# A change to a kernel

A Trainium2 kernel in Tile for eight cores. Each change is traced through the code before it is run; then its result is given, and at the end why.

## The inputs

From the reference program:

~~~python
kernel_name = 'mk_conv_preact_d2_conv_nchw128_449385'
~~~

The reference program's inputs, by name, type and shape, before any split over the cores:

~~~text
x: bfloat16 [4, 128, 64, 160]
L0_conv_w1: bfloat16 [128, 128]
L0_conv_b1: bfloat16 [128]
L0_conv_g1: bfloat16 [128]
L0_conv_be1: bfloat16 [128]
L0_conv_m1: bfloat16 [128]
L0_conv_v1: bfloat16 [128]
L0_conv_off_w: bfloat16 [27, 256, 3, 3]
L0_conv_off_b: bfloat16 [27]
L0_conv_dcn_w: bfloat16 [128, 128, 3, 3]
L0_conv_dcn_b: bfloat16 [128]
L0_conv_g2: bfloat16 [128]
L0_conv_be2: bfloat16 [128]
L0_conv_m2: bfloat16 [128]
L0_conv_v2: bfloat16 [128]
L1_conv_kernel_td: bfloat16 [128, 1, 9, 128]
L1_conv_kernel_dt: bfloat16 [128, 1, 9, 128]
L1_conv_kernel_lr: bfloat16 [128, 1, 9, 128]
L1_conv_kernel_rl: bfloat16 [128, 1, 9, 128]
~~~

## The kernel

This version passes the check below.

~~~python
from contextlib import ExitStack
import numpy as np
import ml_dtypes
from concourse import bass, mybir
from concourse.libnrt import (
    TRN2_NUM_CORES_PER_NODE,
    PhysicalAddress,
    get_dma_mask_from_physical,
    logical_to_physical_core_id,
)
from concourse.masks import make_identity
C, H, W = 128, 64, 160
HH = 32
BF = mybir.dt.bfloat16
F32 = mybir.dt.float32
ALU = mybir.AluOpType
ACTF = mybir.ActivationFunctionType
POOL = mybir.EngineType.Pool
ENGS = {mybir.EngineType.PE, mybir.EngineType.DVE, mybir.EngineType.Activation, POOL, mybir.EngineType.SP}
WY, WX = 4, 6
SY, SX = 10, 12
NWR, NWC = 9, 27
CHUNKS = ((88, 160), (32, 88), (0, 32))
GROUPS = ((0, 2), (2, 5), (5, 9))
HP, WP = 38, 164
F = 36 * WP
def input_shard_spec():
    return {"x": (("core_a", "core_b"), None, None, None)}
def slot_x(t):
    return 12 * t
def slot_y(t):
    return 10 * t
def tables():
    ex = np.zeros((128, 128), np.float32)
    ey = np.zeros((128, 128), np.float32)
    em = np.zeros((128, 128), np.float32)
    cst = np.zeros((128, 3), np.float32)
    for t in range(9):
        ky, kx = t // 3 - 1, t % 3 - 1
        for s in range(SX):
            p = slot_x(t) + s
            for j in range(4):
                ex[32 * j + 2 * t + 1, p] = 1
            ex[27 + kx + 1, p] = 1
            cst[p, 0] = 3 - s
        for s in range(SY):
            p = slot_y(t) + s
            for j in range(4):
                ey[32 * j + 2 * t, p] = 1
                em[32 * j + 18 + t, p] = 1
            ey[32 + 27 + ky + 1, p] = 1
            cst[p, 1] = 3 - s
    for c in range(18):
        for j in range(4):
            ex[32 * j + c, 108 + c] = 1
        cst[108 + c, 2] = 1
    pat = np.zeros((128, 2, 2, W), np.float32)
    for d in range(3):
        for par in range(2):
            for r in range(2):
                pat[27 + d, par, r] = (np.arange(W) + d) % 6
                pat[32 + 27 + d, par, r] = (2 * par + r + d) % 4
    grp = np.zeros((128, 128), np.float32)
    for g in range(32):
        grp[4 * g:4 * g + 4, 4 * g:4 * g + 4] = 0.25
    msk = np.zeros((256, 2), np.float32)
    msk[:128, 1] = 1
    msk[128:, 0] = 1
    tb = np.concatenate([ex, ey, em, pat.reshape(128, -1)], 1).astype(ml_dtypes.bfloat16)
    return tb, np.concatenate([grp, cst], 1), msk
def arms(tc):
    for arm in tc.SwitchCoreId([POOL], n=4 * TRN2_NUM_CORES_PER_NODE):
        lg = arm.logical
        base = lg - lg % 8
        phys = [logical_to_physical_core_id(base + r, arm.node_id_4 & 1, trn_type="TRN2") for r in range(8)]
        yield lg % 8, arm.pa.phys, phys
def transfer(ps, pd, taken, n, src, dst, sem):
    free = get_dma_mask_from_physical(ps, pd) & ~taken
    mine = [e for e in range(16) if free >> e & 1][:n]
    assert len(mine) == n
    mask = sum(1 << e for e in mine)
    pa = PhysicalAddress.from_phys(pd)
    return mask, bass.RemoteDMATransfer(
        dma_engine_mask=mask, srcs=[src],
        dsts=[bass.Dst(dst, rid=pa.rid, pnc=pa.pnc, write_sem=sem)], alu_op=bass.HOSTGEN_ALU_COPY)
def gn_scale(nc, pool, psp, ab, grp, mhalf, eps, tag):
    ps = psp.tile([128, 2], F32, name="gnps" + tag)
    nc.tensor.matmul(ps[:], grp, ab[:], start=True, stop=True)
    m = pool.tile([128, 2], F32, name="gnm" + tag)
    nc.vector.tensor_scalar(m[:], ps[:], 1.0, None, ALU.mult)
    v = pool.tile([128, 1], F32, name="gnv" + tag)
    nc.vector.scalar_tensor_tensor(out=v[:], in0=m[:, 0:1], scalar=m[:, 0:1], in1=m[:, 1:2], op0=ALU.mult, op1=ALU.subtract)
    e = pool.tile([128, 1], F32, name="gne" + tag)
    nc.vector.tensor_scalar(e[:], v[:], -1.0, eps, ALU.mult, ALU.add)
    r = pool.tile([128, 1], F32, name="gnr" + tag)
    nc.gpsimd.tensor_tensor(r[:], e[:], mhalf[:], ALU.pow)
    nb = pool.tile([128, 1], F32, name="gnb" + tag)
    nc.vector.scalar_tensor_tensor(out=nb[:], in0=m[:, 0:1], scalar=-1.0, in1=r[:], op0=ALU.mult, op1=ALU.mult)
    return r, nb
def bn_fold(nc, pool, raw, tag, mhalf):
    e = pool.tile([128, 1], F32, name="bne" + tag)
    nc.vector.tensor_scalar(e[:], raw[:, 3:4], 1.0, 1e-5, ALU.mult, ALU.add)
    r = pool.tile([128, 1], F32, name="bnr" + tag)
    nc.gpsimd.tensor_tensor(r[:], e[:], mhalf[:], ALU.pow)
    d = pool.tile([128, 1], F32, name="bnd" + tag)
    nc.vector.tensor_tensor(d[:], raw[:, 4:5], raw[:, 2:3], ALU.subtract)
    yield
    inv = pool.tile([128, 1], F32, name="bni" + tag)
    nc.vector.tensor_tensor(inv[:], r[:], raw[:, 0:1], ALU.mult)
    bias = pool.tile([128, 1], F32, name="bnb" + tag)
    nc.vector.scalar_tensor_tensor(out=bias[:], in0=d[:], scalar=inv[:], in1=raw[:, 1:2], op0=ALU.mult, op1=ALU.add)
    yield inv, bias
def kernel(tc, ins, outs):
    nc = tc.nc
    x, out = ins["x"], outs[0]
    with ExitStack() as whole:
        keep = whole.enter_context(tc.sbuf_pool(name="keep", bufs=1))
        xr = keep.tile([128, H + 10, W], BF, name="xr")
        for a, b in ((0, 8), (8, 16), (16, 32), (32, 48), (48, 64)):
            nc.sync.dma_start(out=xr[:, 4 + a:4 + b, :], in_=x[0, :, a:b, :])
        grp = keep.tile([128, 131], F32, name="grp")
        ident = keep.tile([128, 128], BF, name="ident")
        mhalf = keep.tile([128, 1], F32, name="mhalf")
        st2 = keep.tile([128, 16, 6], F32, name="st2")
        warm = keep.tile([128, 1], F32, name="warm")
        mvs = keep.tile([128, 2], F32, name="mvs")
        mvo = keep.tile([128, 2], F32, name="mvo")
        dummy = keep.tile([128, 1], BF, name="dummy")
        nc.vector.memset(warm[:], 0.0)
        nc.scalar.activation(warm[:], warm[:], ACTF.Sigmoid)
        nc.gpsimd.memset(mhalf[:], -0.5)
        make_identity(nc, ident[:])
        l1 = ExitStack()
        with tc.sbuf_pool(name="l0", bufs=1) as pool, tc.tile_pool(name="hatd", bufs=1, space=bass.MemoryType.DRAM) as dram:
            K = conv_state(tc, ins, pool, dram, xr, st2, grp, ident, mhalf)
            with tc.sbuf_pool(name="smp", bufs=2) as sp:
                smp = Sampler(nc, sp, K, K["xf"])
                prepare(tc, ins, K, smp.sbt[0])
                tcc = whole.enter_context(ExitStack())
                cc = tcc.enter_context(tc.collective(replica_groups=[list(range(8))], shared_outs=[xr[:], mvs[:], dummy[:]], sems=2))
                passed = cc.remote_sem_update_broadcast(cc.sems[1]).ins
                offsets(tc, K, smp)
                conv_out(tc, ins, K, smp)
            far_offsets(tc, K)
            nc.vector.bn_aggr(out=mvo[:], in_=st2[:].rearrange("p a b -> p (a b)"))
            nc.vector.scalar_tensor_tensor(out=mvo[:, 1:2], in0=mvo[:, 0:1], scalar=mvo[:, 0:1], in1=mvo[:, 1:2], op0=ALU.mult, op1=ALU.add)
            for rank, ps, phys in arms(tc):
                h = rank % 2
                half = xr[:, 4 + 32 * h:36 + 32 * h, :]
                m1, t1 = transfer(ps, phys[rank ^ 1], 0, 1, mvo[:], mvs[:], cc.sems[0].sem)
                m2, t2 = transfer(ps, phys[rank ^ 1], m1, 15, half, half, cc.sems[0].sem)
                cc.remote_dma_fused([t2, t1])
            cell = l1.enter_context(tc.sbuf_pool(name="l1", bufs=1, side="right"))
            z = cell.tile([128, W, H + 8], BF, name="z")
            wk = {n: cell.tile([128, 9, 128], BF, name="wk" + n) for n in ("td", "dt", "lr", "rl")}
            with tc.sbuf_pool(name="yp", bufs=1) as yp:
                y = yp.tile([128, H, W + 8], BF, name="y")
                with tc.psum_pool(name="l1g", bufs=2) as pg:
                    for i, n in enumerate(wk):
                        raw = K["xn"][:].rearrange("p a b -> p (a b)")[:, 1152 * i:1152 * i + 1152].rearrange("p (k c) -> p k c", k=9)
                        for a in (0, 5):
                            b = min(9, a + 5)
                            p = pg.tile([128, 5, 128], BF, name="ptk")
                            for k in range(a, b):
                                nc.tensor.transpose(p[:, k - a, :], raw[:, k, :], ident[:])
                            nc.scalar.copy(wk[n][:, a:b, :], p[:, 0:b - a, :])
                    nc.gpsimd.memset(y[:, :, 0:4], 0.0)
                    nc.gpsimd.memset(y[:, :, 164:168], 0.0)
                    nc.gpsimd.memset(z[:, :, 0:4], 0.0)
                    nc.gpsimd.memset(z[:, :, 68:72], 0.0)
                    cc.wait_inc(cc.sems[0], 16, acquire=[xr[:], mvs[:]])
                    cc.wait_inc(cc.sems[1], passed.remote_sem_inc(), acquire=[dummy[:]])
                    tcc.close()
                    ab = cell.tile([128, 2], F32, name="ab2")
                    nc.vector.tensor_scalar(ab[:], mvs[:], 0.5, None, ALU.mult)
                    nc.vector.scalar_tensor_tensor(out=ab[:], in0=mvo[:], scalar=0.5, in1=ab[:], op0=ALU.mult, op1=ALU.add)
                    rs, nb = gn_scale(nc, cell, pg, ab, grp[:, 0:128], mhalf, 1e-5, "2")
                sweep_rows(tc, xr[:, 4:68, :], y, z, wk, rs, nb)
        sweep_columns(tc, out, xr[:, 4:68, :], z, wk, ident)
        l1.close()
def conv_state(tc, ins, pool, dram, xr, st2, grp, ident, mhalf):
    nc = tc.nc
    K = dict(x=ins["x"], half=nc.partition_id() % 2, pool=pool, xr=xr, st2=st2, grp=grp, ident=ident, mhalf=mhalf)
    K["hxd"] = [dram.tile([SX, b - a, 9, 4 * WP], BF, name=f"hxd{j}") for j, (a, b) in enumerate(GROUPS)]
    K["hyd"] = [dram.tile([SY, b - a, 9, 4 * WP], BF, name=f"hyd{j}") for j, (a, b) in enumerate(GROUPS)]
    K["woff"] = pool.tile([128, 18, 32], BF, name="woff")
    K["wd"] = pool.tile([128, 9, 128], BF, name="wd")
    K["w1"] = pool.tile([128, 128], BF, name="w1")
    K["xf"] = pool.tile([128, 42, 168], BF, name="xf")
    K["xn"] = pool.tile([128, 34, W], BF, name="xn")
    K["ff"] = pool.tile([128, 34, 162], BF, name="ff")
    K["bias"] = {n: pool.tile([128, 1], F32, name="bias" + n) for n in ("ex", "ey", "em")}
    K["bt"] = pool.tile([128, 1], F32, name="bt")
    K["b1"] = pool.tile([128, 1], F32, name="b1")
    K["tbt"] = pool.tile([128, 1024], BF, name="tbt")
    K["tb"] = {n: K["tbt"][:, 128 * i:128 * i + 128] for i, n in enumerate(("ex", "ey", "em"))}
    K["mk"] = pool.tile([128, 2], F32, name="mk")
    K["nvi"] = pool.tile([1, 2], mybir.dt.int32, name="nvi")
    K["nvf"] = pool.tile([1, 2], F32, name="nvf")
    K["mx"] = pool.tile([128, 2 * W], BF, name="mx")
    return K
def prepare(tc, ins, K, dwt):
    nc = tc.nc
    x, xr, grp, ident, mhalf, half = (K[n] for n in ("x", "xr", "grp", "ident", "mhalf", "half"))
    xf, xn, ff, mk, tbt, tb, bias, pool = (K[n] for n in ("xf", "xn", "ff", "mk", "tbt", "tb", "bias", "pool"))
    tbh, fth, msk = tables()
    cst = grp[:, 128:131]
    dw = K["dw"] = dwt[:].rearrange("p a b -> p (a b)")[:, 0:1152].rearrange("p (c k) -> p c k", k=9)
    def slabs(i):
        a, b = ((0, 8), (8, 16), (16, 29), (29, 42))[i]
        rs, nb = K["rs"], K["nb"]
        a2, b2 = max(0, a - 4), min(34, b - 4)
        nc.scalar.activation(xn[:, a2:b2, :], xr[:, bass.ds(half * 32 + 3 + a2, b2 - a2), :], ACTF.Identity, bias=nb[:], scale=rs[:])
        nc.vector.tensor_scalar(xf[:, a:b, 4:164], xr[:, bass.ds(half * 32 + a, b - a), ::-1], rs[:], nb[:], ALU.mult, ALU.add)
        if i == 0:
            nc.vector.tensor_scalar(xf[:, 0:4, 4:164], xf[:, 0:4, 4:164], mk[:, 0:1], None, ALU.mult)
    with (
        tc.sbuf_pool(name="prep", bufs=1) as prep,
        tc.psum_pool(name="preps", bufs=1) as pps,
        tc.manual_schedule(engines=ENGS),
    ):
        ow = prep.tile([32, 256, 9], BF, name="ow")
        w1r = prep.tile([128, 128], BF, name="w1r")
        ob = prep.tile([27, 1], BF, name="ob")
        raw = prep.tile([128, 10], BF, name="bnraw")
        names = ("g1", "be1", "m1", "v1", "b1", "g2", "be2", "m2", "v2", "dcn_b")
        for i in range(5):
            nc.gpsimd.dma_start(out=raw[:, i:i + 1], in_=ins["L0_conv_" + names[i]][:].unsqueeze(1))
        nc.gpsimd.memset(ow[:], 0.0)
        nc.gpsimd.dma_start(out=ob[:], in_=ins["L0_conv_off_b"][:].unsqueeze(1))
        nc.gpsimd.dma_start(out=mk[:], in_=nc.inline_tensor(msk, name="t_msk")[bass.ds(half * 128, 128), :])
        nc.gpsimd.memset(xr[:, 0:4, :], 0.0)
        nc.gpsimd.memset(xr[:, 68:74, :], 0.0)
        nc.gpsimd.memset(xf[:, :, 0:4], 0.0)
        nc.gpsimd.memset(xf[:, :, 164:168], 0.0)
        nc.gpsimd.memset(K["mx"][96:128, :], 0.0)
        nc.sync.dma_start(out=ow[0:27], in_=ins["L0_conv_off_w"].rearrange("o c a b -> o c (a b)"))
        nc.sync.dma_start(out=w1r[:], in_=ins["L0_conv_w1"][:, :])
        nc.sync.dma_start(out=grp[:], in_=nc.inline_tensor(fth, name="t_grp")[:, :])
        nc.sync.dma_start(out=tbt[:], in_=nc.inline_tensor(tbh, name="t_tb")[:, :])
        nc.sync.dma_start(out=dw, in_=ins["L0_conv_dcn_w"].rearrange("o c a b -> o c (a b)"))
        for i in range(5, 10):
            nc.sync.dma_start(out=raw[:, i:i + 1], in_=ins["L0_conv_" + names[i]][:].unsqueeze(1))
        xv = xr[:, 4:68, :].rearrange("p h w -> p (h w)")
        st = prep.tile([128, 13, 6], F32, name="st")
        acc = prep.tile([128, 2, 2], F32, name="acc")
        junk = ff[:].rearrange("p a b -> p (a b)")
        for n, i in enumerate([0, 1, 2, 3, 4, 10, 11, 12, 13, 14, 15, 16, 17]):
            nc.vector.bn_stats(out=st[:, n, :], in_=xv[:, 512 * i:512 * i + 512])
            if n == 8:
                fold1 = bn_fold(nc, pool, raw[:, 0:5], "1", mhalf)
                next(fold1)
            if n == 11:
                inv1, c1 = next(fold1)
                nc.vector.tensor_copy(K["b1"][:], c1[:])
        for k, (a, b) in enumerate(((5, 10), (18, 20))):
            nc.scalar.activation(junk[:, 0:512 * (b - a)], xv[:, 512 * a:512 * b], ACTF.Identity, accum_out=acc[:, k, 0:1])
            nc.scalar.activation(junk[:, 0:512 * (b - a)], xv[:, 512 * a:512 * b], ACTF.Square, accum_out=acc[:, k, 1:2])
        mv = prep.tile([128, 2], F32, name="mv")
        nc.vector.bn_aggr(out=mv[:], in_=st[:].rearrange("p a b -> p (a b)"))
        ab = prep.tile([128, 2], F32, name="ab")
        nc.vector.scalar_tensor_tensor(out=mv[:, 1:2], in0=mv[:, 0:1], scalar=mv[:, 0:1], in1=mv[:, 1:2], op0=ALU.mult, op1=ALU.add)
        nc.vector.tensor_tensor(acc[:, 0, :], acc[:, 0, :], acc[:, 1, :], ALU.add)
        nc.vector.tensor_scalar(acc[:, 0, :], acc[:, 0, :], 1.0 / 10240, None, ALU.mult)
        nc.vector.scalar_tensor_tensor(out=ab[:], in0=mv[:], scalar=0.65, in1=acc[:, 0, :], op0=ALU.mult, op1=ALU.add)
        pt = pps.tile([128, 18, 32], BF, name="pt")
        for hf in range(2):
            for k in range(9):
                nc.tensor.transpose(pt[:, hf * 9 + k, :], ow[:, 128 * hf:128 * hf + 128, k], ident[0:32, 0:32])
        rs, nb = gn_scale(nc, pool, pps, ab, grp[:, 0:128], mhalf, 1e-5, "1")
        K.update(rs=rs, nb=nb)
        nc.gpsimd.memset(ff[:, :, 0:1], 0.0)
        nc.gpsimd.memset(ff[:, :, 161:162], 0.0)
        nc.scalar.activation(w1r[:], w1r[:], ACTF.Identity, scale=inv1[:])
        p2 = pps.tile([128, 128], BF, name="ptv")
        nc.tensor.transpose(p2[:], w1r[:], ident[:])
        nc.scalar.copy(K["w1"][:], p2[:])
        nc.scalar.copy(K["woff"][:], pt[:])
        slabs(0)
        pb = pps.tile([128, 3], F32, name="pb")
        for i, n in enumerate(("ex", "ey", "em")):
            nc.tensor.matmul(pb[:, i:i + 1], tb[n][0:27, :], ob[:], start=True, stop=True, skip_group_check=True)
        nc.vector.tensor_tensor(bias["ex"][:], pb[:, 0:1], cst[:, 0:1], ALU.add)
        nc.vector.tensor_tensor(bias["ey"][:], pb[:, 1:2], cst[:, 1:2], ALU.add)
        nc.vector.tensor_copy(bias["em"][:], pb[:, 2:3])
        fold2 = bn_fold(nc, pool, raw[:, 5:10], "2", mhalf)
        next(fold2)
        slabs(1)
        slabs(2)
        slabs(3)
        inv2, c2 = next(fold2)
        nc.vector.tensor_copy(K["bt"][:], c2[:])
        nc.vector.tensor_scalar(dw, dw, inv2[:], None, ALU.mult)
        nc.vector.tensor_scalar(xf[:, 36:42, 4:164], xf[:, 36:42, 4:164], mk[:, 1:2], None, ALU.mult)
def offset_conv(nc, K, po, g):
    m = 0
    for hf in range(2):
        for k in range(9):
            ky, kx = k // 3 - 1, k % 3 - 1
            j = m % 4
            if hf == 0:
                rhs = K["xf"][:, 2 * g + 4 + ky:2 * g + 6 + ky, 4 + kx:164 + kx]
            else:
                rhs = K["ff"][:, 2 * g + 1 + ky:2 * g + 3 + ky, 1 + kx:161 + kx]
            nc.tensor.matmul(po[32 * j:32 * j + 32], K["woff"][:, hf * 9 + k, :], rhs, start=m < 4, stop=m >= 14, skip_group_check=True)
            m += 1
def pattern(K, g):
    return K["tbt"][:, 384 + (g % 2) * 2 * W:384 + (g % 2 + 1) * 2 * W].rearrange("p (r w) -> p r w", r=2)
def offsets(tc, K, smp):
    nc = tc.nc
    xn, ff, mk, b1, w1, mx, bias = (K[n] for n in ("xn", "ff", "mk", "b1", "w1", "mx", "bias"))
    with (
        tc.sbuf_pool(name="hat", bufs=1) as hp,
        tc.sbuf_pool(name="offp", bufs=3) as op,
        tc.psum_pool(name="offps", bufs=2) as ops,
    ):
        hx, hy = hat_planes(nc, hp)
        off = {}
        def feat(g):
            p = ops.tile([128, 2, W], F32, name="pm")
            nc.tensor.matmul(p[:], w1[:], xn[:, 2 * g:2 * g + 2, :], start=True, stop=True)
            if g % 2:
                nc.scalar.activation(ff[:, 2 * g:2 * g + 2, 1:161], p[:], ACTF.Identity, bias=b1[:])
            else:
                nc.vector.tensor_scalar(ff[:, 2 * g:2 * g + 2, 1:161], p[:], b1[:], None, ALU.add)
            if g == 0:
                nc.vector.tensor_scalar(ff[:, 0:1, 1:161], ff[:, 0:1, 1:161], mk[:, 0:1], None, ALU.mult)
            if g == 16:
                nc.vector.tensor_scalar(ff[:, 33:34, 1:161], ff[:, 33:34, 1:161], mk[:, 1:2], None, ALU.mult)
        def conv(g):
            po = ops.tile([128, 2, W], F32, name="po")
            offset_conv(nc, K, po, g)
            off[g] = op.tile([128, 2, W], BF, name="o27", bufs=4)
            nc.vector.tensor_tensor(off[g][:], po[:], pattern(K, g), ALU.add)
        with tc.manual_schedule(engines=ENGS):
            for g in range(3):
                feat(g)
            for i in range(9):
                if i < 8:
                    conv(2 * i)
                    conv(2 * i + 1)
                    for g in (2 * i + 3, 2 * i + 4):
                        if g < 17:
                            feat(g)
                if i == 4:
                    for a, b in ((0, 8), (8, 9)):
                        p = ops.tile([128, b - a, 128], BF, name="po")
                        for k in range(a, b):
                            nc.tensor.transpose(p[:, k - a, :], K["dw"][:, :, k], K["ident"][:])
                        nc.scalar.copy(K["wd"][:, a:b, :], p[:])
                if i == 8:
                    smp.product(0, 0)
                    smp.product(0, 1)
                if i:
                    for g in (2 * i - 2, 2 * i - 1):
                        ax = hats(nc, op, ops, K, [off[g]], g, bias["ex"], bias["ey"], hx, hy)
                        nc.vector.tensor_tensor(mx[96:128, :], mx[96:128, :], ax[96:128].rearrange("p a b -> p (a b)"), ALU.max)
                if i == 8:
                    smp.spread(2)
                if i in (2, 5, 8):
                    store_hats(nc, K, hx, hy, i // 3)
                if i == 2:
                    smp.spread(0)
                    smp.spread(1)
                    smp.window_copy(0)
            smp.product(0, 2)
            for _ in smp.transposes(0, ops, "po", nc.scalar.copy):
                pass
def conv_out(tc, ins, K, smp):
    nc = tc.nc
    xr, st2, ff, bt, ident, half = (K[n] for n in ("xr", "st2", "ff", "bt", "ident", "half"))
    with (
        tc.sbuf_pool(name="smp2", bufs=3) as sp2,
        tc.psum_pool(name="psx", bufs=2) as psx,
        tc.psum_pool(name="pss", bufs=4) as pss,
        tc.psum_pool(name="psw", bufs=2) as psw,
    ):
        def finish(g, p):
            nc.tensor.matmul(p[:], ident[:], ff[:, 2 * g + 1:2 * g + 3, 1:161], start=False, stop=True, skip_group_check=True)
            o = sp2.tile([128, 2, W], BF, name="orl")
            nc.scalar.activation(o[:], p[:], ACTF.Relu, bias=bt[:])
            rows = xr[:, bass.ds(half * 32 + 4 + 2 * g, 2), :]
            nc.gpsimd.tensor_tensor(rows, o[:], rows, ALU.add)
            return lambda: nc.vector.bn_stats(out=st2[:, g, :], in_=rows.rearrange("p a b -> p (a b)"))
        def rings():
            m1 = sp2.tile([128, 1], F32, name="m1")
            nc.vector.tensor_reduce(m1[96:128], K["mx"][96:128, :], mybir.AxisListType.X, ALU.max)
            m2 = sp2.tile([128, 1], BF, name="m2")
            nc.vector.tensor_tensor(m2[96:128], m1[96:128], K["grp"][96:128, 130:131], ALU.mult)
            pq = psw.tile([128, 2, W], F32, name="pw")
            pf = pq[0:1, 0, 0:32]
            nc.tensor.matmul(pf, m2[96:128, :], ident[96:128, 96:128], start=True, stop=True)
            m3 = sp2.tile([1, 2], F32, name="m3")
            nc.vector.tensor_reduce(m3[:, 0:1], pf, mybir.AxisListType.X, ALU.max)
            nc.vector.tensor_scalar(m3[:, 1:2], m3[:, 0:1], 0.1, 1.2, ALU.mult, ALU.add)
            nc.vector.tensor_scalar(m3[:, 1:2], m3[:, 1:2], 14.0, None, ALU.min)
            nc.vector.scalar_tensor_tensor(out=m3[:, 1:2], in0=m3[:, 0:1], scalar=3.0, in1=m3[:, 1:2], op0=ALU.is_ge, op1=ALU.mult)
            nc.vector.tensor_copy(K["nvi"][:, 0:1], m3[:, 1:2])
            nc.vector.tensor_scalar(m3[:, 0:1], m3[:, 1:2], 7.0, None, ALU.min)
            nc.vector.tensor_copy(K["nvi"][:, 1:2], m3[:, 0:1])
            nc.vector.tensor_copy(K["nvf"][:], K["nvi"][:])
        def weights():
            raw = K["xn"][:].rearrange("p a b -> p (a b)")
            for i, n in enumerate(("td", "dt", "lr", "rl")):
                nc.sync.dma_start(out=raw[:, 1152 * i:1152 * i + 1152].rearrange("p (k c) -> p k c", k=9), in_=ins["L1_conv_kernel_" + n][:, 0, :, :])
        with tc.manual_schedule(engines=ENGS):
            smp.run({1: rings, 7: weights}, sp2, psx, pss, psw, finish)
def far_offsets(tc, K):
    nc = tc.nc
    x, half, xr, st2, nvi = K["x"], K["half"], K["xr"], K["st2"], K["nvi"]
    n = nc.values_load(nvi[0:1, 0:1], min_val=0, max_val=14)
    ny = nc.values_load(nvi[0:1, 1:2], min_val=0, max_val=7)
    PR, PC = 216, 504
    with tc.If(n > 0):
        with tc.tile_pool(name="fbd", bufs=1, space=bass.MemoryType.DRAM) as dp, tc.sbuf_pool(name="fb", bufs=1) as fb:
            xpad = dp.tile([128, PR, PC], BF, name="xpad")
            acc = fb.tile([128, HH, W], F32, name="acc")
            xs = fb.tile([128, 42, 168], BF, name="xs")
            zero = fb.tile([128, 2, W], BF, name="zero")
            one = fb.tile([1, 128], F32, name="one")
            vb = fb.tile([128, 2], F32, name="vb")
            fx0 = fb.tile([128, 1], F32, name="fx0")
            fx = fb.tile([128, 1], F32, name="fx")
            fy = fb.tile([128, 1], F32, name="fy")
            nc.vector.memset(acc[:], 0.0)
            nc.vector.memset(zero[:], 0.0)
            nc.vector.memset(one[:], 1.0)
            with tc.sbuf_pool(name="fbz", bufs=1) as zp, tc.psum_pool(name="fbp", bufs=1) as pp:
                zt = zp.tile([128, 8, PC], BF, name="zt")
                nc.vector.memset(zt[:], 0.0)
                for r in range(0, PR, 8):
                    nc.sync.dma_start(out=xpad[:, r:r + 8, :], in_=zt[:])
                xa = zp.tile([128, H, W], BF, name="xa")
                xq = zp.tile([128, H, W], BF, name="xq")
                nc.sync.dma_start(out=xa[:], in_=x[0])
                nc.vector.tensor_scalar(xq[:], xa[:, :, ::-1], K["rs"][:], K["nb"][:], ALU.mult, ALU.add)
                nc.sync.dma_start(out=xpad[:, 74:74 + H, 172:172 + W], in_=xq[:])
                p = pp.tile([128, 2], F32, name="vbp")
                nc.tensor.matmul(p[:], one[:], K["nvf"][:], start=True, stop=True)
                nc.vector.tensor_copy(vb[:], p[:])
            nc.vector.scalar_tensor_tensor(out=fx0[:], in0=vb[:, 0:1], scalar=12.0, in1=K["bias"]["ex"][:], op0=ALU.mult, op1=ALU.add)
            nc.vector.scalar_tensor_tensor(out=fy[:], in0=vb[:, 1:2], scalar=10.0, in1=K["bias"]["ey"][:], op0=ALU.mult, op1=ALU.add)
            with tc.For_i(0, 2 * ny + 1, 1) as ia:
                nc.vector.tensor_copy(fx[:], fx0[:])
                with tc.For_i(0, 2 * n + 1, 1) as ib:
                    r0 = nc.s_assert_within(half * 32 + 70 + ia * 10 - ny * 10, 0, PR - 42)
                    c0 = nc.s_assert_within(168 + ib * 12 - n * 12, 0, PC - 168)
                    nc.sync.dma_start(out=xs[:], in_=xpad[:, bass.ds(r0, 42), bass.ds(c0, 168)])
                    with (
                        tc.sbuf_pool(name="fbh", bufs=1) as hp,
                        tc.sbuf_pool(name="fbo", bufs=2) as op,
                        tc.psum_pool(name="fbops", bufs=2) as ops,
                    ):
                        hx, hy = hat_planes(nc, hp)
                        for g in range(16):
                            po = ops.tile([128, 2, W], F32, name="po")
                            offset_conv(nc, K, po, g)
                            of = op.tile([128, 2, W], F32, name="of")
                            nc.vector.tensor_tensor(of[:], po[:], pattern(K, g), ALU.add)
                            hi = op.tile([128, 2, W], BF, name="hi")
                            nc.vector.tensor_copy(hi[:], of[:])
                            lo = op.tile([128, 2, W], BF, name="lo")
                            nc.vector.tensor_tensor(lo[:], of[:], hi[:], ALU.subtract)
                            hats(nc, op, ops, K, [hi, lo], g, fx, fy, hx, hy)
                        for j in range(len(GROUPS)):
                            store_hats(nc, K, hx, hy, j)
                    with (
                        tc.sbuf_pool(name="fbs", bufs=1) as sp,
                        tc.sbuf_pool(name="fbs2", bufs=1) as sp2,
                        tc.psum_pool(name="fbx", bufs=2) as psx,
                        tc.psum_pool(name="fbss", bufs=4) as pss,
                        tc.psum_pool(name="fbw", bufs=2) as psw,
                    ):
                        def finish(g, p):
                            nc.tensor.matmul(p[:], K["ident"][:], zero[:], start=False, stop=True, skip_group_check=True)
                            nc.vector.tensor_tensor(acc[:, 2 * g:2 * g + 2, :], acc[:, 2 * g:2 * g + 2, :], p[:], ALU.add)
                            return lambda: None
                        smp = Sampler(nc, sp, K, xs, lean=True)
                        smp.window_copy(0)
                        for _ in smp.transposes(0, psx):
                            pass
                        smp.spread(0)
                        smp.product(0)
                        smp.run({}, sp2, psx, pss, psw, finish)
                    nc.vector.tensor_scalar(fx[:], fx[:], -12.0, None, ALU.add)
                nc.vector.tensor_scalar(fy[:], fy[:], -10.0, None, ALU.add)
            own = xr[:, bass.ds(half * 32 + 4, 32), :]
            nc.sync.dma_start(out=own, in_=x[0, :, bass.ds(half * 32, 32), :])
            nc.vector.tensor_tensor(acc[:], acc[:], K["ff"][:, 1:33, 1:161], ALU.add)
            nc.scalar.activation(acc[:], acc[:], ACTF.Relu, bias=K["bt"][:])
            nc.vector.tensor_tensor(own, own, acc[:], ALU.add)
            for g in range(16):
                rows = xr[:, bass.ds(half * 32 + 4 + 2 * g, 2), :]
                nc.vector.bn_stats(out=st2[:, g, :], in_=rows.rearrange("p a b -> p (a b)"))
def hat_planes(nc, hp):
    hx = hp.tile([128, HP * WP + 8], BF, name="hx")
    hy = hp.tile([128, HP * WP + 8], BF, name="hy")
    for h in (hx, hy):
        v = h[:, 2 * WP:34 * WP].rearrange("p (r c) -> p r c", c=WP)
        nc.gpsimd.memset(h[:, 0:2 * WP], 0.0)
        nc.gpsimd.memset(h[:, 34 * WP:HP * WP + 8], 0.0)
        nc.gpsimd.memset(v[:, :, 0:2], 0.0)
        nc.gpsimd.memset(v[:, :, 162:164], 0.0)
    return hx, hy
def hats(nc, op, ops, K, o27, g, bx, by, hx, hy):
    def expand(p, n):
        for i, o in enumerate(o27):
            nc.tensor.matmul(p[:], K["tb"][n], o[:], start=i == 0, stop=i + 1 == len(o27))
    hv = [h[:, (2 * g + 2) * WP:(2 * g + 4) * WP].rearrange("p (r c) -> p r c", c=WP)[:, :, 2:162] for h in (hx, hy)]
    px = ops.tile([128, 2, W], F32, name="px")
    expand(px, "ex")
    ax = op.tile([128, 2, W], BF, name="ax")
    nc.scalar.activation(ax[:], px[:], ACTF.Abs, bias=bx[:])
    py = ops.tile([128, 2, W], F32, name="py")
    expand(py, "ey")
    ay = op.tile([128, 2, W], BF, name="ay")
    nc.scalar.activation(ay[:], py[:], ACTF.Abs, bias=by[:])
    pm = ops.tile([128, 2, W], F32, name="pm")
    expand(pm, "em")
    am = op.tile([128, 2, W], BF, name="am")
    nc.scalar.activation(am[:], pm[:], ACTF.Sigmoid, bias=K["bias"]["em"][:])
    nc.vector.tensor_scalar(hv[0], ax[:], 1.0, -1.0, ALU.min, ALU.add)
    nc.vector.tensor_scalar(ay[:], ay[:], 1.0, -1.0, ALU.min, ALU.add)
    nc.vector.tensor_tensor(hv[1], ay[:], am[:], ALU.mult)
    return ax
def store_hats(nc, K, hx, hy, j):
    r0, r1 = GROUPS[j]
    n = (r1 - r0) * 4 * WP
    for t in range(9):
        ky, kx = t // 3 - 1, t % 3 - 1
        o = (4 * r0 + 1 - ky) * WP + 1 - kx
        for eng, h, d, p, m in ((nc.sync, hx, K["hxd"], slot_x(t), SX), (nc.gpsimd, hy, K["hyd"], slot_y(t), SY)):
            eng.dma_start(out=d[j][:, :, t, :], in_=h[p:p + m, o:o + n].rearrange("p (k f) -> p k f", k=r1 - r0))
class Sampler:
    def __init__(self, nc, sp, K, xf, lean=False):
        self.nc, self.sp, self.K, self.xf = nc, sp, K, xf
        self.SB, self.S = {}, {}
        self.lean = lean
        self.sbt = [sp.tile([128, 36, 162], BF, name="SB0", bufs=1)]
    def spread(self, wr):
        nc, K = self.nc, self.K
        j = next(k for k, (a, b) in enumerate(GROUPS) if a <= wr < b)
        S = self.sp.tile([128, F], BF, name="S", bufs=2 if self.lean else 3)
        hyb = self.sp.tile([128, F], BF, name="hyb", bufs=1 if self.lean else 2)
        sx = K["hxd"][j][:, wr - GROUPS[j][0]].rearrange("s t f -> s (t f)")
        sy = K["hyd"][j][:, wr - GROUPS[j][0]].rearrange("s t f -> s (t f)")
        f = F // 3
        for t in range(3):
            nc.sync.dma_start(out=S[0:120, f * t:f * t + f], in_=sx[:, f * t:f * t + f].unsqueeze(0).broadcast_to([SY, SX, f]))
            nc.sync.dma_start(out=hyb[0:120, f * t:f * t + f], in_=sy[:, f * t:f * t + f].unsqueeze(1).broadcast_to([SY, SX, f]))
        self.S[wr] = S, hyb
    def product(self, wr, part=None):
        S, hyb = self.S[wr]
        f = F // 3
        for t in range(3) if part is None else (part,):
            self.nc.vector.tensor_tensor(S[0:120, f * t:f * t + f], S[0:120, f * t:f * t + f], hyb[0:120, f * t:f * t + f], ALU.mult)
    def window_copy(self, wr, copy=None):
        self.xw = self.sp.tile([128, NWC, SY, SX], BF, name="xw", bufs=1)
        for e in range(2):
            v = self.xf[:, 4 * wr:4 * wr + SY, 6 * e:6 * e + 162].rearrange("p a (w s) -> p a w s", s=6)
            (copy or self.nc.gpsimd.tensor_copy)(self.xw[:, :, :, 6 * e:6 * e + 6].rearrange("p w a s -> p a w s"), v)
    def transposes(self, wr, pool=None, name="pxt", copy=None):
        nc, xw = self.nc, self.xw
        xT = self.xT = self.sp.tile([128, NWC, 128], BF, name="xT")
        for a in range(0, NWC, 8):
            n = min(8, NWC - a)
            p = (pool or self.psx).tile([128, 8, 128], BF, name=name)
            for i in range(n):
                nc.tensor.transpose(p[0:120, i, :], xw[:, a + i, :, :].rearrange("p a b -> p (a b)"), self.K["ident"][:])
                if i + 1 < n:
                    yield
            (copy or nc.vector.tensor_copy)(xT[0:120, a:a + n, :], p[0:120, 0:n, :])
            yield
        if wr + 1 < NWR:
            self.window_copy(wr + 1, copy)
    def project(self, g):
        nc = self.nc
        p = self.psw.tile([128, 2, W], F32, name="pw")
        for t in range(9):
            ky, kx = t // 3 - 1, t % 3 - 1
            q0 = 2 * g + 1 + ky
            parts = [(0, 2)] if q0 // 4 == (q0 + 1) // 4 else [(0, 1), (1, 2)]
            for a, b in parts:
                q = q0 + a
                src = self.SB[q // 4][:, 4 * t + q % 4:4 * t + q % 4 + b - a, 1 + kx:161 + kx]
                nc.tensor.matmul(p[:, a:b, :], self.K["wd"][:, t, :], src, start=t == 0, stop=False, skip_group_check=True)
            yield
        self.late.append(self.finish(g, p))
    def sample(self, wr, xT, steps):
        nc = self.nc
        sb = self.SB[wr] = self.sbt[wr % 3]
        nr = 4 if wr + 1 < NWR else 2
        S = self.S[wr][0][:].rearrange("p (k c) -> p k c", c=WP)
        for wa in range(0, NWC, 2):
            n = min(2, NWC - wa)
            p = self.pss.tile([128, 9, 4, 12], F32, name="psm")
            for i in range(n):
                wc = wa + i
                if nr == 4:
                    rhs = S[0:120, :, 6 * wc:6 * wc + 6]
                    o = p[:].rearrange("p t r c -> p (t r) c")[:, :, 6 * i:6 * i + 6]
                else:
                    rhs = S[0:120].rearrange("p (t r) c -> p t r c", t=9)[:, :, 0:nr, 6 * wc:6 * wc + 6]
                    o = p[:, :, 0:nr, 6 * i:6 * i + 6]
                nc.tensor.matmul(o, xT[0:120, wc, :], rhs, start=True, stop=True, skip_group_check=True)
            dst = sb[:].rearrange("p (t r) c -> p t r c", t=9)[:, :, 0:nr, 6 * wa:6 * wa + 6 * n]
            nc.scalar.copy(dst, p[:, :, 0:nr, 0:6 * n])
            left = 14 - wa // 2 - 1
            for _ in range(-(-len(steps) // max(left, 1)) if left else len(steps)):
                if steps:
                    steps.pop(0)()
    def run(self, extra, sp2, psx, pss, psw, finish):
        self.sp2, self.psx, self.pss, self.psw, self.finish = sp2, psx, pss, psw, finish
        def one(g):
            return lambda: next(g, None)
        def many(g, n):
            return [one(g) for _ in range(n)]
        self.late = []
        self.sbt += [sp2.tile([128, 36, 162], BF, name=f"SB{i}", bufs=1) for i in (1, 2)]
        for wr in range(NWR):
            cur = self.xT
            late, self.late = self.late, []
            rest = late + ([extra[wr]] if wr in extra else [])
            ahead = wr + 1 if self.lean else wr + 2
            if ahead < NWR and ahead not in self.S:
                self.spread(ahead)
            turn, prod, proj = [], [], []
            if wr + 1 < NWR:
                turn = many(self.transposes(wr + 1), NWC + 1)
                prod = [(lambda t: lambda: self.product(wr + 1, t))(t) for t in range(3)]
            for g in (2 * wr - 3, 2 * wr - 2):
                if g >= 0:
                    proj += many(self.project(g), 10)
            work = proj[0:8] + rest[0:1] + turn[0:8] + prod[0:1] + turn[8:16] + proj[8:13] + prod[1:2] + turn[16:24] + rest[1:] + turn[24:] + prod[2:] + proj[13:]
            self.sample(wr, cur, work)
        late, self.late = self.late, []
        for f in late:
            f()
        for _ in self.project(15):
            pass
        for f in self.late:
            f()
PED = {mybir.EngineType.PE, mybir.EngineType.DVE}
def sweep_rows(tc, x1v, y, z, wk, rs, nb):
    nc = tc.nc
    nc.vector.tensor_scalar(y[:, 0:2, 4:164], x1v[:, 0:2, :], rs[:], nb[:], ALU.mult, ALU.add)
    for a, b in ((2, 4), (4, 8), (8, 16), (16, 32), (32, 48), (48, 64)):
        nc.scalar.activation(y[:, a:b, 4:164], x1v[:, a:b, :], ACTF.Identity, bias=nb[:], scale=rs[:])
    with tc.psum_pool(name="ps1", bufs=8) as psp, tc.manual_schedule(engines=PED):
        def tail(i, h):
            nc.gpsimd.tensor_copy(z[:, :, 4 + h], y[:, h, 4:164])
        sweep(nc, psp, y, W, wk["td"], list(range(H)), (52, 28, 28), None)
        sweep(nc, psp, y, W, wk["dt"], list(range(H - 1, -1, -1)), (52, 28, 28), tail)
def sweep_columns(tc, out, x1v, z, wk, ident):
    nc = tc.nc
    with tc.sbuf_pool(name="fin", bufs=1) as fin:
        fc = [fin.tile([128, H, b - a], BF, name=f"fc{i}") for i, (a, b) in enumerate(CHUNKS)]
        G = [fin.tile([128, 4, H, b - a], BF, name=f"G{i}") for i, (a, b) in enumerate(CHUNKS)]
        for g in G:
            nc.gpsimd.memset(g[:], 0.0)
        with tc.psum_pool(name="ps2", bufs=7) as psp, tc.psum_pool(name="ps2w", bufs=1) as psw, tc.manual_schedule(engines=PED):
            sweep(nc, psp, z, H, wk["lr"], list(range(W)), (36, 16, 12), None, (psw.tile([128, 96], F32, name="idle"), ident[:]))
        with (
            tc.psum_pool(name="ps3", bufs=7) as psp,
            tc.psum_pool(name="ps3w", bufs=1) as psw,
            tc.collective(replica_groups=[list(range(8))], shared_outs=[g[:] for g in G], sems=len(CHUNKS)) as tcc,
            tc.manual_schedule(engines=PED),
        ):
            def arrive(c):
                a, b = CHUNKS[c]
                for i in range(4):
                    (nc.sync, nc.scalar)[i % 2].dma_start(out=out[i][:, :, a:b], in_=G[c][:, i])
            def last(i, w):
                c = next(k for k, (a, b) in enumerate(CHUNKS) if a <= w < b)
                a, b = CHUNKS[c]
                nc.gpsimd.tensor_tensor(fc[c][:, :, w - a], x1v[:, :, w], z[:, w, 4:68], ALU.add)
                if c and w == b - 8:
                    for rank, ps, phys in arms(tc):
                        if rank == 0:
                            tcc.wait_inc(tcc.sems[c - 1], 96, acquire=[G[c - 1][:]])
                    arrive(c - 1)
                if w > a:
                    return
                for rank, ps, phys in arms(tc):
                    h = rank % 2
                    mask, t = transfer(ps, phys[0], 0, 16 if rank < 4 else 8, fc[c][:, 32 * h:32 * h + 32, :], G[c][:, rank // 2, 32 * h:32 * h + 32, :], tcc.sems[c].sem)
                    tcc.remote_dma_fused([t])
                    if rank == 0 and c == len(CHUNKS) - 1:
                        tcc.wait_inc(tcc.sems[c], 96, acquire=[G[c][:]])
            sweep(nc, psp, z, H, wk["rl"], list(range(W - 1, -1, -1)), (36, 16, 12), last, (psw.tile([128, 96], F32, name="idle"), ident[:]))
        arrive(len(CHUNKS) - 1)
def pieces(s, n, width, left, right):
    b = [b for b in range((-4 * s) % width, n, width) if left <= b <= n - right]
    return zip([0] + b, b + [n])
def sweep(nc, psp, buf, n, wk, lines, shape, after, warm=None):
    if after:
        after(0, lines[0])
    for s in range(1, len(lines)):
        cur, prev = lines[s], lines[s - 1]
        for lo, hi in pieces(s, n, *shape):
            p = psp.tile([128, 96], mybir.dt.float32, name="swp")
            for k in range(9):
                nc.tensor.matmul(p[:, 0:hi - lo], wk[:, k, :], buf[:, prev, lo + k:hi + k], start=k == 0, stop=k == 8)
            nc.vector.scalar_tensor_tensor(out=buf[:, cur, 4 + lo:4 + hi], in0=p[:, 0:hi - lo], scalar=0.0,
                                           in1=buf[:, cur, 4 + lo:4 + hi], op0=ALU.max, op1=ALU.add)
        if warm:
            nc.tensor.matmul(warm[0][:], warm[1], warm[1][:, 0:96], start=True, stop=True, skip_group_check=True)
        if after:
            after(s, cur)
~~~

## The check

Each version is built for the chip and then run in the instruction-level simulator with its race detector on. The run must end, and the outputs must be finite and agree with the reference within bounds. A version can fail by a data race, a semaphore race, a deadlock, NaN or inf, wrong values, a read of memory that it has not written, or a refusal by the build. The simulator fills memory that was never written with NaN and refuses most reads of bytes that still belong to an earlier tile. Tile gives a tile its slot at its first write; tiles of one tag take their slots in the order in which the code first writes them, while other ready work may be reordered; a deadlock over slots is found when the kernel is built.

## Change 1, to the kernel above

~~~diff
--- before.py
+++ after.py
@@ -207,13 +207,19 @@
     cst = grp[:, 128:131]
     dw = K["dw"] = dwt[:].rearrange("p a b -> p (a b)")[:, 0:1152].rearrange("p (c k) -> p c k", k=9)
     def slabs(i):
-        a, b = ((0, 8), (8, 16), (16, 29), (29, 42))[i]
+        a, b = ((0, 8), (8, 16), (16, 24), (24, 33), (33, 42))[i]
         rs, nb = K["rs"], K["nb"]
         a2, b2 = max(0, a - 4), min(34, b - 4)
         nc.scalar.activation(xn[:, a2:b2, :], xr[:, bass.ds(half * 32 + 3 + a2, b2 - a2), :], ACTF.Identity, bias=nb[:], scale=rs[:])
         nc.vector.tensor_scalar(xf[:, a:b, 4:164], xr[:, bass.ds(half * 32 + a, b - a), ::-1], rs[:], nb[:], ALU.mult, ALU.add)
         if i == 0:
             nc.vector.tensor_scalar(xf[:, 0:4, 4:164], xf[:, 0:4, 4:164], mk[:, 0:1], None, ALU.mult)
+        if i == 4:
+            nc.vector.tensor_scalar(xf[:, 36:42, 4:164], xf[:, 36:42, 4:164], mk[:, 1:2], None, ALU.mult)
+    def weights():
+        inv2, c2 = next(fold2)
+        nc.vector.tensor_copy(K["bt"][:], c2[:])
+        nc.vector.tensor_scalar(dw, dw, inv2[:], None, ALU.mult)
     with (
         tc.sbuf_pool(name="prep", bufs=1) as prep,
         tc.psum_pool(name="preps", bufs=1) as pps,
@@ -222,7 +228,7 @@
         ow = prep.tile([32, 256, 9], BF, name="ow")
         w1r = prep.tile([128, 128], BF, name="w1r")
         ob = prep.tile([27, 1], BF, name="ob")
-        raw = prep.tile([128, 10], BF, name="bnraw")
+        raw = K["raw"] = pool.tile([128, 10], BF, name="bnraw")
         names = ("g1", "be1", "m1", "v1", "b1", "g2", "be2", "m2", "v2", "dcn_b")
         for i in range(5):
             nc.gpsimd.dma_start(out=raw[:, i:i + 1], in_=ins["L0_conv_" + names[i]][:].unsqueeze(1))
@@ -283,15 +289,10 @@
         nc.vector.tensor_tensor(bias["ex"][:], pb[:, 0:1], cst[:, 0:1], ALU.add)
         nc.vector.tensor_tensor(bias["ey"][:], pb[:, 1:2], cst[:, 1:2], ALU.add)
         nc.vector.tensor_copy(bias["em"][:], pb[:, 2:3])
-        fold2 = bn_fold(nc, pool, raw[:, 5:10], "2", mhalf)
+        fold2 = bn_fold(nc, pool, K["raw"][:, 5:10], "2", mhalf)
         next(fold2)
         slabs(1)
-        slabs(2)
-        slabs(3)
-        inv2, c2 = next(fold2)
-        nc.vector.tensor_copy(K["bt"][:], c2[:])
-        nc.vector.tensor_scalar(dw, dw, inv2[:], None, ALU.mult)
-        nc.vector.tensor_scalar(xf[:, 36:42, 4:164], xf[:, 36:42, 4:164], mk[:, 1:2], None, ALU.mult)
+    K.update(rest=[lambda: slabs(2), lambda: slabs(3), lambda: slabs(4), weights])
 def offset_conv(nc, K, po, g):
     m = 0
     for hf in range(2):
@@ -342,6 +343,8 @@
                     for g in (2 * i + 3, 2 * i + 4):
                         if g < 17:
                             feat(g)
+                if i < 4:
+                    K["rest"][i]()
                 if i == 4:
                     for a, b in ((0, 8), (8, 9)):
                         p = ops.tile([128, b - a, 128], BF, name="po")
~~~

### Trace

1. The diff, hunk by hunk.
 - Hunk 1: `slabs` gets five ranges, the last three (16,24), (24,33), (33,42). The mask of `xf[:, 36:42]` moves into `i == 4`. A closure `weights()` holds the second half of `fold2`, `K["bt"]` and the scaling of `dw`.
 - Hunk 2: `raw` moves from pool `prep` to `pool` (l0), 20 bytes a partition.
 - Hunk 3: `slabs(2)`, `slabs(3)`, the fold tail, `dw` and the mask leave `prepare`. `K["rest"]` carries four callables out. Buffers: `xr` (read), `xn`, `xf`, `dw`, `bt`.
 - Hunk 4: `offsets` calls `K["rest"][i]()` for i = 0..3 after the convs and feats of that trip. No semaphore, PSUM tag or bank is altered.

2. Does each feature row exist before `feat` reads it? `slabs` writes `xn` rows a-4..b-4. Slab 0 gives 0..3, slab 1 gives 4..11, slab 2 gives 12..19, slab 3 gives 20..28, slab 4 gives 29..33. Before the loop, `feat(0..2)` reads rows 0..5. Trip 0 runs `feat(3)`, `feat(4)`: rows 6..9, then slab 2. Trip 1 runs `feat(5)`, `feat(6)`: rows 10..13, then slab 3. Trip 2 runs `feat(7)`, `feat(8)`: rows 14..17, then slab 4. Trip 3 runs `feat(9)`, `feat(10)`: rows 18..21. The last, `feat(16)`, reads 32..33. Every row is written earlier in code, so Tile sees a read after a write.

3. Does each `xf` row exist before `conv` reads it? `conv(g)` reads rows 2g+3 to 2g+6. Trip 0 (g = 1) reaches row 8 of 0..15 written. Trip 1 (g = 3) reaches 12. Trip 2 (g = 5) reaches 16, with slab 2 having written to 23. Trip 3 (g = 7) reaches 20. Trip 7 (g = 15) reaches 36, after slab 4 and its mask. `smp.window_copy(0)` at i = 2 reads rows 0..9. These hold.

4. Are the closures sound after `prepare` returns? `fold2` is a local bound before any call of `weights`. Its `d` and `r` are in l0, and `raw[:, 6:7]`, read as `raw[:, 1:2]` of the slice after the resume, now lives in l0 rather than in the closed `prep`. `rs`, `nb` came from `gn_scale` with `pool`, also l0. `dw` is a view of `SB0` in `smp`, first overwritten by `sample`. `weights` runs at i = 3 and the transposes of `K["dw"]` at i = 4. `bt` is first read in `conv_out`. The new l0 tiles `bni2` and `bnb2` were l0 tiles before as well. Growth is one small tile, so no sum is needed.

5. Are the moved instructions legal, and can the engine orders lock? ScalarE and VectorE read SBUF `xr` and write SBUF. In the manual order the PE waits only for slabs that stand earlier on ScalarE and VectorE, and those wait on `nb`, `rs` and `xr`, which are complete before. `xn`'s later overwrite by the kernel weights is extra 7 of `run`, long after. No cycle forms.

6. What changes around `xr`? Between `prepare` and `offsets` stand
 `cc = tcc.enter_context(tc.collective(..., shared_outs=[xr[:], mvs[:], dummy[:]], sems=2))`
 and `passed = cc.remote_sem_update_broadcast(cc.sems[1]).ins`.
 Opening the collective offers this core's `xr` to its peers. Previously all reads of `xr` by `prepare` stood before this point. Now slabs 2, 3 and 4 read `xr` after it. The question is whether those reads touch rows that a peer writes.

7. Rows by half. The sender does `half = xr[:, 4 + 32 * h:36 + 32 * h, :]` and writes the same rows in the core `rank ^ 1`. So an h = 0 core has rows 36..67 written by its peer, and an h = 1 core has rows 4..35 written.
 - h = 0: slab 2 reads 16..23 for `xf`, slab 3 reads 24..32, slab 4 reads 33..41. The `xn` read of slab 4 is 3+29..3+34, that is 32..36. Thus slab 4 reads rows 36..41, inside the peer's target.
 - h = 1: slab 2 starts at 48, slab 4 ends at 73. All lie outside 4..35.
 So the lower-half cores (ranks 0, 2, 4, 6) read halo rows that the peer overwrites with its conv output.

8. Is that read ordered before the peer's write? The peer's transfer `cc.remote_dma_fused([t2, t1])` follows its own `conv_out` and `far_offsets`. The only signals from rank 0 that precede it are those of the collective's opening and the broadcast, both placed before `offsets(tc, K, smp)`. The wait on the broadcast, `cc.wait_inc(cc.sems[1], passed.remote_sem_inc(), acquire=[dummy[:]])`, stands after the peer's send, so it does not hold the send. On rank 0, `cc.wait_inc(cc.sems[0], 16, acquire=[xr[:], mvs[:]])` orders later readers after arrival, not earlier readers before it. The Trainium skill's overview says that engines run independently and synchronize only through semaphores, and that unsynced access to the same memory is a real hazard. No semaphore carries "slab 4 done" from rank 0 to rank 1.

9. Could dependence tracking on rank 0 close it? Local tracking orders rank 0's own instructions; the write is issued by rank 1. Could the opening signal wait for slab 4? It is traced before slab 4 and can depend only on accesses traced before it. Later reads of `xr` within the collective do occur in the passing code: `finish` uses `half * 32 + 4 + 2 * g`, rows of the own half only, and `far_offsets` reloads `xa` from `x[0]` instead of reading the other half of `xr`. Those stay off the target rows. Slab 4 does not.

10. In time the peer's write comes a whole `conv_out` later, so the values would probably be right; the fault is the missing order, which a race detector reports irrespective of timing. Slabs, masks, folds and tile lifetimes close. The forecast is a data race on `xr` rows 36..41 of the even ranks, between slab 4's ScalarE and VectorE reads and the odd rank's remote DMA write.

Verdict before the run: it fails with a data race (chance of passing: 10 in 100).

### Result

The version failed with a data race.

~~~text
concourse.bass_interp.WorkerRaceCondition: Worker process crashed during simulation: 1 (exit code 1), 3 (exit code 1), 7 (exit code 1)
Worker 1 raised bass_rust.RaceCondition: Multi-core race on xr_97: prior op issued by core 0, current op issued by core 1 (detected on core 0)
WRITE(xr_97) without proper synchronization with prior op READ(xr_97) which is core 0 Activation instruction #23, but this WRITE is only synchronized with core 0 Activation instructions through #10.
Prior Instruction I-502 : ACT Activation out=[dt.bfloat16@xn_140_set+4640:[[5440, 128], [1, 800]]] in=[dt.bfloat16@xr_97_set:R[Activation_tmp_35571][[11840, 128], [1, 800]], dt.float32@gnb1_257_set:[[1, 128], [1, 1]], dt.float32@gnr1_255_set:[[1, 128], [1, 1]], 0] func=ActivationFunctionType.Identity  update:S[Activation_88]++1 layer=timed_kernel
Current Instruction I-4458 :  PL RemoteDMAHostgenTriggerAnt wait:S[monotonic_255]>=R[Pool_monotonic_255_cnt] out=[dt.bfloat16@xr_97_set+5760:[[11840, 128], [1, 5120]], dt.float32@mvs_108_set:[[2, 128], [1, 2]]] in=[dt.bfloat16@xr_97_set+5760:[[11840, 128], [1, 5120]], dt.float32@mvo_109_set:[[2, 128], [1, 2]]] local_sem_update=SyncUpdate(sync_type='semaphore', id=133, ant_name='DMAHOSTGEN2_88', update_mode='sem-add-imm', update_value=16, update_reg=None) dma_engine_masks=[65534, 1] alu_ops=[0, 0] n_srcs=[1, 1] n_dsts=[1, 1] dst_core_ids=[4, 4] dst_routing_ids=[0, 0] dst_write_sems=[101, 101] d [cut]
Prior Instruction Traceback:
File "kernel.py", line 142, in kernel
offsets(tc, K, smp)
File "kernel.py", line 347, in offsets
K["rest"][i]()
File "kernel.py", line 295, in <lambda>
K.update(rest=[lambda: slabs(2), lambda: slabs(3), lambda: slabs(4), weights])
File "kernel.py", line 213, in slabs
nc.scalar.activation(xn[:, a2:b2, :], xr[:, bass.ds(ha
~~~

## Trying a fix

Steps 7 and 8 found it. The prior read, core 0's Activation #23, starts at xn element 4640 = 29 * 160 and takes 800, five rows: slab 4. Core 1's write starts at xr element 5760 = 36 * 160. Only slab 4 must be read before the collective opens; slabs 2 and 3 stop at row 32 or lie past 35.

~~~diff
--- before.py
+++ after.py
@@ -293,5 +293,6 @@
         next(fold2)
         slabs(1)
-    K.update(rest=[lambda: slabs(2), lambda: slabs(3), lambda: slabs(4), weights])
+        slabs(4)
+    K.update(rest=[lambda: slabs(2), lambda: slabs(3), weights])
 def offset_conv(nc, K, po, g):
     m = 0
@@ -344,5 +345,5 @@
                         if g < 17:
                             feat(g)
-                if i < 4:
+                if i < 3:
                     K["rest"][i]()
                 if i == 4:
~~~

Slab 4's two reads of xr now precede the opening, which offers xr and follows its earlier readers. Slabs 2 and 3 keep off the peer's target on both halves. Every row still precedes its feat or conv, and the weights fold at trip 2 precedes the transposes at trip 4. No tile is added. The remaining risk is a fault in the late closures that the race hid; the traced lifetimes make it small. Chance of passing: 90 in 100.

The patched version was refused by the build.

~~~text
(TensorScalarPtr: I-267)Source Kernel "test_kernel:timed_kernel"File "kernel.py",line 214 [INTERNAL_ERROR] [NCC_IBIR243] Access pattern out of bounds. Pattern: [[11840,128],[160,8],[-1,160]] - Please open a support ticket at https:/issues/new. You may also be able to obtain more information using the 'XLA_IR_DEBUG' and 'XLA_HLO_DEBUG' environment variables.
~~~

### A second try, on top of the first

The run neither confirms nor refutes the first cause; the message is another, a refused access, and names no race. Line 214 is the VectorE read in slabs: 11840 = 74 * 160 is a partition of xr, [160,8] eight rows, [-1,160] the reversed columns. Its start is held in a register, from half * 32 + a; the last column adds 159. Counted from that start the pattern is in bounds; counted from 0 it begins at -159. Likely the build misses the start. Why the same line passed in the first kernel is not shown. A repair can keep the negative step off the register-held start. Reversing the write to xf, whose start is static, gives the same mirror and serves all five slabs.

~~~diff
--- before.py
+++ after.py
@@ -212,5 +212,5 @@
         a2, b2 = max(0, a - 4), min(34, b - 4)
         nc.scalar.activation(xn[:, a2:b2, :], xr[:, bass.ds(half * 32 + 3 + a2, b2 - a2), :], ACTF.Identity, bias=nb[:], scale=rs[:])
-        nc.vector.tensor_scalar(xf[:, a:b, 4:164], xr[:, bass.ds(half * 32 + a, b - a), ::-1], rs[:], nb[:], ALU.mult, ALU.add)
+        nc.vector.tensor_scalar(xf[:, a:b, 4:164][:, :, ::-1], xr[:, bass.ds(half * 32 + a, b - a), :], rs[:], nb[:], ALU.mult, ALU.add)
         if i == 0:
             nc.vector.tensor_scalar(xf[:, 0:4, 4:164], xf[:, 0:4, 4:164], mk[:, 0:1], None, ALU.mult)
~~~

Input column j now lands in xf column 163 - j, where the old line put it, so values stay. The read of xr steps forward from its register, and the backward write starts at a * 168 + 163 and ends at column 4 of the same row. Rows, engines and order stay, so the cure of the race stands. The risks are a builder that dislikes a reversed output and a cause of the refusal that the message leaves out. Chance of passing: 66 in 100.

The patched version passed the check.

The run confirms that both patches together pass, though not on a chip: no race is reported, and a forward read with a reversed write is accepted. It does not show why line 214 was refused, so "the build misses the start" remains a guess at left-out lines. "Counted from 0 it begins at -159" is false: it begins at 0 and reaches -159. The race is cured; only slab 4's deferral is given up.

## Why change 1 failed

The deciding rule comes from the race message: a peer's write needs synchronization with the earlier read. In the first kernel every `slabs` call stood in `prepare`, before `tc.collective(... shared_outs=[xr[:], ...])`, so entering the collective could cover those reads; neither the opening nor `remote_sem_update_broadcast` can cover a later one.

The refusal is a second matter. Its message gives only the rule that an access pattern must stay in bounds. The passing run bears out that the build accepts the mirror with the negative step on the static `xf` write, but the printed lines do not show what made the old form fail.

On a chip only the checker objects, because the peer sends after its whole `conv_out`, though no chip run shows this.

The trace in hindsight. The forecast was right. Steps 7 and 8 decided it. The message shows the ScalarE read. The VectorE `xf` read of rows 33 to 41 is likely a second pair, not named by the message.

Two numbers in step 7 are right for `xf` only. For h = 1, "slab 2 starts at 48" leaves out the `xn` read, which starts at 32 + 3 + 12 = 47. That is still outside 4 to 35. For h = 0, "slab 3 reads 24..32" leaves out row 23, where its `xn` read starts. That is still below 36.

The first result bears out the answer in step 9: the opening does not cover slab 4 once it is traced later. The patched version passes with slab 4 before the opening and slabs 2 and 3 after it, which agrees with the row ranges of step 7. That the values would be right in the failing version, in step 10, is a guess and not run. The trace did not foresee the refused access pattern.

To carry over. When reads of a buffer are moved later, check whether they cross the opening of a collective that lists the buffer in `shared_outs`, and compare their rows, halos included, with the rows a peer writes. Where they overlap, either the reads stay before the opening, or a signal sent after them must be one that the peer waits for before its write.
